# A change to a kernel

A Trainium2 kernel in raw Bass. Each change is traced through the code before it is run; then its result is given, and at the end why.

## The inputs

From the reference program:

~~~python
kernel_name = 'mk_seq_preln_d2_jaxref_r8_6b8b0d'
~~~

The reference program's inputs, by name, type and shape:

~~~text
L0_attn_x: float32 [4, 512, 128]
L0_attn_Wd_q_w: float32 [128, 64]
L0_attn_Wd_q_b: float32 [64]
L0_attn_Wu_q_w: float32 [64, 128]
L0_attn_Wu_q_b: float32 [128]
L0_attn_Wq_r_w: float32 [64, 128]
L0_attn_Wq_r_b: float32 [128]
L0_attn_Wk_r_w: float32 [128, 128]
L0_attn_Wk_r_b: float32 [128]
L0_attn_Wd_kv_w: float32 [128, 64]
L0_attn_Wd_kv_b: float32 [64]
L0_attn_Wu_k_w: float32 [64, 128]
L0_attn_Wu_k_b: float32 [128]
L0_attn_Wu_v_w: float32 [64, 128]
L0_attn_Wu_v_b: float32 [128]
L0_attn_Wo_w: float32 [128, 128]
L0_attn_Wo_b: float32 [128]
L0_ffn_Wqkv: float32 [6, 128, 3072]
L0_ffn_q_scale: float32 [6, 64]
L0_ffn_k_scale: float32 [6, 64]
L0_ffn_Wo: float32 [6, 1024, 128]
L0_ffn_ln_g: float32 [6, 128]
L0_ffn_ln_b: float32 [6, 128]
L0_ffn_W1: float32 [6, 128, 682]
L0_ffn_b1: float32 [6, 682]
L0_ffn_W2: float32 [6, 341, 128]
L0_ffn_b2: float32 [6, 128]
L1_attn_wq: float32 [128, 128]
L1_attn_bq: float32 [128]
L1_attn_wk: float32 [128, 128]
L1_attn_bk: float32 [128]
L1_attn_wv: float32 [128, 128]
L1_attn_bv: float32 [128]
L1_attn_wo: float32 [128, 128]
L1_attn_bo: float32 [128]
L1_ffn_gate_w: float32 [16, 128]
L1_ffn_w1: float32 [16, 128, 512]
L1_ffn_w2: float32 [16, 512, 128]
~~~

## The kernel

This version passes the check below. Parts that the changes do not touch are left out, as marked.

~~~python
from contextlib import ExitStack
import concourse.bass as bass
from concourse import mybir
import numpy as np
F32 = mybir.dt.float32
BF16 = mybir.dt.bfloat16
U32 = mybir.dt.uint32
I32 = mybir.dt.int32
ALU = mybir.AluOpType
ACT = mybir.ActivationFunctionType
AX = mybir.AxisListType
P = 128
BATCH, SEQ = 4, 512
TILES = SEQ // P
TOKENS = BATCH * SEQ
NT = TOKENS // P
EPS = 1e-5
AH, AD = 16, 8
HG = 4
PAIRS_A = AH // 2
UNITS = TILES * HG
PAIRQ = 2 * UNITS
GROUPS = [[(0, 0, 1, 3), (24, 1, 2, 1), (40, 1, 1, 1)], [(0, 0, 3, 1), (24, 0, 1, 2), (40, 1, 1, 1)]]
MAX_ROW = 48
SROWS = 56
SINGLES = TILES * AH
NEV = [9, 5]
ORDER = [0, 1, 3, 2]
AV = 32
DEPTH, LH, LD, WIN = 6, 16, 64, 32
PAIRS = LH // 2
INNER = LH * LD
FF = int(P * 4 * 2 / 3)
FCH = [(0, 128), (128, 128), (256, FF - 256)]
NEG = -1e30
SCALE = [float(np.sqrt(np.float32(AH + 64 + 64))), float(np.sqrt(np.float32(AD)))]
PACKED = ["L0_attn_Wd_q_w+L0_attn_Wd_kv_w", "L0_attn_Wk_r_w", "wkr_swapped", "L0_attn_Wo_w", "wo_t",
          "wq_t", "wq_swapped", "wk_t", "wk_swapped", "wv_t"]
PACKED_LOW = ["L0_attn_Wu_q_w", "L0_attn_Wu_k_w", "L0_attn_Wu_v_w", "L0_attn_Wq_r_w", "wqr_swapped"]
BIASES = ["L0_attn_Wd_q_b", "L0_attn_Wd_kv_b", "L0_attn_Wu_q_b", "L0_attn_Wu_k_b",
          "L0_attn_Wq_r_b", "bqr_swapped", "L0_attn_Wk_r_b", "bkr_swapped", "L0_attn_Wu_v_b", "L0_attn_Wo_b",
          "L1_attn_bq", "bq_swapped", "L1_attn_bk", "bk_swapped", "L1_attn_bv", "L1_attn_bo"]
NE = 16
CAP = 160
HC = CAP // 2
SLOTS = NE * CAP
class Chain:
    def __init__(self, eng, sem, start):
        self.eng, self.sem, self.value = eng, sem, start
    def link(self, ins):
        ins.then_inc(self.sem, 1)
        self.value = self.value + 1
        self.eng.wait_ge(self.sem, self.value)
def build(nc, I, out):
    with ExitStack() as ctx:
        def sb(name, shape, dt=F32):
            return ctx.enter_context(nc.sbuf_tensor(name, shape, dt))
        def sem(name):
            return ctx.enter_context(nc.semaphore(name))
        bank = ctx.enter_context(nc.psum_tensor("bank", [P, 8, 512], F32))
# ... lines 61 to 74 left out
        def pair(names, j, n=2):
            return names[:, j * P:(j + n) * P].rearrange("p (a d) -> p a d", d=P)
# ... lines 77 to 81 left out
        bias = sb("bias", [P, 16])
# ... lines 83 to 88 left out
        lb = sb("lb", [P, 10])
# ... lines 90 to 93 left out
        sqn = sb("sqn", [P, SEQ])
        xn = xc
# ... lines 96 to 144 left out
        RING = 4
# ... lines 146 to 154 left out
        disp = nc.dram_tensor("dispatch_rows", (SLOTS + TOKENS, P), F32, kind="Internal").ap()
        part_rows = nc.dram_tensor("part_rows", (BATCH, 2, 3, 2, AD, PAIRS_A * SEQ), BF16, kind="Internal").ap()
        yrow = nc.dram_tensor("expert_rows", (SLOTS, P), F32, kind="Internal").ap()
        kflat = kbuf[:, :]
        raw_of = [v[:, 0:6 * SEQ].rearrange("p (a t) -> p a t", t=SEQ) for v in (kflat, big[:, 2:4, :].rearrange("p a t -> p (a t)"))]
        def projections(a, b):
            xn, raw, v = xc_of[ORDER.index(b) % 2], raw_of[b % 2], zT[:, b, :]
            if a == 0:
                return [(wdq[:, :], xn, cq, bias[0:64, 0:1]), (wdkv[:, :], xn, ckv, bias[0:64, 1:2]),
                        (wqr[:, 0, :], cq, raw[:, 0, :], bias[:, 4:5]), (wqr[:, 1, :], cq, raw[:, 1, :], bias[:, 5:6]),
                        (wuq[:, :], cq, raw[:, 2, :], bias[:, 2:3]),
                        (wkr[:, 0, :], xn, raw[:, 3, :], bias[:, 6:7]), (wkr[:, 1, :], xn, raw[:, 4, :], bias[:, 7:8]),
                        (wuk[:, :], ckv, raw[:, 5, :], bias[:, 3:4]), (wuv[:, :], ckv, v, None)]
            return [(wq1[:, 0, :], xn, raw[:, 0, :], bias[:, 10:11]), (wq1[:, 1, :], xn, raw[:, 1, :], bias[:, 11:12]),
                    (wk1[:, 0, :], xn, raw[:, 3, :], bias[:, 12:13]), (wk1[:, 1, :], xn, raw[:, 4, :], bias[:, 13:14]),
                    (wv1[:, :], xn, v, None)]
# ... lines 171 to 174 left out
        ln_mean, ln_c, ln_sq, ln_var, ln_r, ln_i, ln_out = (
            sem(n) for n in ("ln_mean", "ln_c", "ln_sq", "ln_var", "ln_r", "ln_i", "ln_out"))
# ... lines 177 to 187 left out
        ld_s, ld_q, ld_k, ld_w, ld_f = sem("ld_s"), sem("ld_q"), sem("ld_k"), sem("ld_w"), sem("ld_f")
# ... lines 189 to 195 left out
        l_xt, l_xe, l_px, l_pc, l_mm, l_mw, l_m, l_res, l_xf, l_fn = (
            sem(n) for n in ("l_xt", "l_xe", "l_px", "l_pc", "l_mm", "l_mw", "l_m", "l_res", "l_xf", "l_fn"))
# ... lines 198 to 206 left out
        LAST = DEPTH * BATCH - 1
        def raws(i):
            return big[:, i % 2, :]
        def nrm(i):
            return small[:, 2 + i % 2, :]
        def rden(i):
            return small[:, 6, (i % 2) * LH:(i % 2 + 1) * LH]
        def probs(i):
            return sc[:, i % 2, :]
        def layer_slots(eng, slot):
            for it in range(2):
                for i in range(TILES):
                    slot(it, 0, it, i, 2)
            with eng.Fori(0, DEPTH - 1) as l:
                for j in range(2, 2 + BATCH):
                    for i in range(TILES):
                        slot(l * BATCH + j, l + j // BATCH, j % BATCH, i, 2)
            for it in (LAST - 1, LAST):
                for i in range(TILES):
                    slot(it, DEPTH - 1, it % BATCH, i, min(2, (LAST - it) * TILES + TILES - 1 - i))
        block = ctx.enter_context(nc.Block())
        def settle(eng):
            eng.sem_inc(settled, 1)
        def ln_mean_of(pe, src, b0):
            pe.matmul(bank[:, b0, :], mean_w[:, :], src, start=True, stop=True).then_inc(ln_mean, 1)
        def ln_var_of(pe, k, b1):
            pe.wait_ge(ln_sq, k + 1)
            pe.matmul(bank[:, b1, :], mean_w[:, :], sqn[:, :], start=True, stop=True).then_inc(ln_var, 1)
        def ln_centre(dve, k, src, b0):
            dve.wait_ge(ln_mean, k + 1)
            dve.tensor_tensor(xc[:, :], src, bank[:, b0, :], ALU.subtract).then_inc(ln_c, 1)
        def ln_scale(dve, k, dst):
            dve.wait_ge(ln_r, k + 1)
            dve.tensor_tensor(dst, xc[:, :], rstd[:, :], ALU.mult).then_inc(ln_out, 1)
        def ln_squares(act, k):
            act.wait_ge(ln_c, k + 1)
            act.activation(sqn[:, :], xc[:, :], ACT.Square).then_inc(ln_sq, 1)
        def ln_inverse_root(act, k, dst, src):
            act.activation(dst, src, ACT.Ln, bias=eps[:, 0:1]).then_inc(ln_i, 1)
            act.wait_ge(ln_i, k + 1)
            act.activation(dst, dst, ACT.Exp, scale=-0.5).then_inc(ln_r, 1)
        def ln_root(act, k, b1):
            act.wait_ge(ln_var, k + 1)
            ln_inverse_root(act, k, rstd[:, :], bank[:, b1, :])
        def ln_scalar(act, k, b1):
            ln_squares(act, k)
            ln_root(act, k, b1)
# ... lines 254 to 282 left out
        def norm_all_tensor(pe, base):
            pe.wait_ge(step_done, base + 1)
            for b in range(BATCH):
                ln_mean_of(pe, xT[:, b, :], b)
            for b in range(BATCH):
                pe.wait_ge(ln_sq, base + b + 1)
                pe.matmul(bank[:, 4 + b, :], mean_w[:, :], squares_all[:, b, :], start=True, stop=True).then_inc(ln_var, 1)
        def norm_all_scalar(act, base):
            for b in range(BATCH):
                act.wait_ge(ln_c, base + b + 1)
                act.activation(squares_all[:, b, :], zT[:, b, :], ACT.Square).then_inc(ln_sq, 1)
            for b in range(BATCH):
                act.wait_ge(ln_var, base + b + 1)
                ln_inverse_root(act, base + b, roots_all[:, b, :], bank[:, 4 + b, :])
        def norm_all_vector(dve, base):
            dve.wait_ge(step_done, base + 1)
            for b in range(BATCH):
                dve.wait_ge(ln_mean, base + b + 1)
                dve.tensor_tensor(zT[:, b, :], xT[:, b, :], bank[:, b, :], ALU.subtract).then_inc(ln_c, 1)
            for b in range(BATCH):
                dve.wait_ge(ln_r, base + b + 1)
                dve.tensor_tensor(zT[:, b, :], zT[:, b, :], roots_all[:, b, :], ALU.mult).then_inc(step_done, 1)
            dve.wait_ge(step_done, base + BATCH + 1)
            dve.sem_inc(ln_out, BATCH)
# ... lines 307 to 316 left out
        LOADED = 16 * len(later_loads)
        SEED, LAYER0, ATT1, MOE0 = BATCH, 2 * BATCH, (2 + DEPTH) * BATCH, (3 + DEPTH) * BATCH
        WRITTEN = 16 * 6
        STACKED = 16 * 12
        MOVED = 16 * 6
        LDF = 12 * 16
        @block.sync
        def _(sp):
# ... lines 325 to 331 left out
            def clear_rows():
                sp.wait_ge(fill_set, 1)
                for j in range(5):
                    sp.dma_start(disp[j * 512:(j + 1) * 512, :].rearrange("(p r) d -> p (r d)", r=4),
                                 xnat[:, :, :, :].rearrange("p a b d -> p (a b d)")).then_inc(m_zero, 16)
            def load_layer(l, first):
# ... lines 338 to 352 left out
                if not first:
                    sp.wait_ge(step_done, l * BATCH + LAYER0 + 1)
                    settle(sp)
                sp.dma_start(w1[:, :], I["L0_ffn_W1"][l, :, :]).then_inc(ld_f, 16)
                sp.dma_start(w2[:, 0:2, :], I["L0_ffn_W2"][l, 0:256, :].rearrange("(a p) d -> p a d", p=P)).then_inc(ld_f, 16)
                sp.dma_start(w2[0:FCH[2][1], 2, :], I["L0_ffn_W2"][l, 256:FF, :]).then_inc(ld_f, 16)
                for j, name in enumerate(("L0_ffn_ln_g", "L0_ffn_ln_b", "L0_ffn_b2")):
                    sp.dma_start(lb[:, j:j + 1], I[name][l, :].rearrange("(p o) -> p o", o=1)).then_inc(ld_f, 16)
                for j in range(6):
                    c0, n = FCH[j % 3]
                    c0 += FF * (j // 3)
                    sp.dma_start(lb[0:n, 3 + j:4 + j], I["L0_ffn_b1"][l, c0:c0 + n].rearrange("(p o) -> p o", o=1)).then_inc(ld_f, 16)
            def write_parts(a, b):
                n = a * BATCH + ORDER.index(b)
                for which in range(2):
                    sp.wait_ge((a_qf, a_kf)[which], 3 * n + 3)
                    for part in range(3):
                        sp.dma_start(part_rows[b, which, part].rearrange("r d (p t) -> p (r d) t", t=SEQ),
                                     parts_of[b % 2][:, 3 * which + part, :]).then_inc(a_scr[b % 2], 16)
# ... lines 372 to 385 left out
            def move_maxima(a, b, half):
                n = a * BATCH + b
                sp.wait_ge(a_tc, 2 * n + half + 1)
                for r in range(2):
                    for part in range(3):
                        o, h = 64 * r + MAX_ROW + part, 32 * part + 8 * half + r
                        c = ((b % 2) * PAIRS_A + 4 * half) * SEQ
                        sp.dma_start(qrow[o:o + 1, c:c + 4 * SEQ], nmT[h:h + 7:2, :]).then_inc(a_nmx, 16)
# ... lines 394 to 430 left out
        def _(pool):
# ... lines 432 to 438 left out
            def clear():
                pool.memset(nmp, 0.0).then_inc(a_clr, 1)
                for j in range(2):
                    pool.memset(va[j][:, :, :, AD + 1:], 0.0).then_inc(a_clr, 1)
                    pool.memset(va[j][:, :, :, AD:AD + 1], 1.0).then_inc(a_clr, 1)
            chp = Chain(pool, a_chp, 0)
            def values(a, b):
                n = a * BATCH + b
                pool.wait_ge(a_raw[a], (ORDER.index(b) + 1) * NEV[a])
                if b >= 2:
                    pool.wait_ge(a_pv, (n - 1) * UNITS)
                pool.tensor_copy(va[b % 2][:, :, :, 0:AD], zT[:, b, :].rearrange("p (c h d) -> p c h d", c=TILES, h=AH)).then_inc(a_vc, 1)
# ... lines 451 to 464 left out
            attention(0)
            pool.wait_ge(step_done, LAYER0 + 1)
            pool.memset(kflat, 0.0).then_inc(zeros_set, 1)
            def turn_swapped(T, i):
                pool.wait_ge(l_raw, 2 * T + 2)
                if not (isinstance(T, int) and T == 0):
                    pool.wait_ge(l_aq, T)
                    pool.wait_ge(l_ak, T)
                q4 = raws(i).rearrange("p (a h d) -> p a h d", a=2, h=LH)
                r4 = rotB.rearrange("p (a h d) -> p a h d", a=2, h=LH)
                tab = rotSl[:, i, :].rearrange("p (a d) -> p a d", a=2).unsqueeze(2).broadcast_to([P, 2, LH, LD])
                h = LD // 2
                pool.tensor_tensor(r4[:, :, :, 0:h], q4[:, :, :, h:], tab[:, :, :, 0:h], ALU.mult).then_inc(l_rb, 1)
                pool.tensor_tensor(r4[:, :, :, h:], q4[:, :, :, 0:h], tab[:, :, :, h:], ALU.mult).then_inc(l_rb, 1)
            def inverse_root(T, i):
                pool.wait_ge(l_gs, T + 1)
                settle(pool)
                ch = Chain(pool, l_chn, T * 3)
                y, s, u = nrm(i), small[:, 0, :], small[:, 4, :]
                ch.link(pool.tensor_tensor(u, y, y, ALU.mult))
                ch.link(pool.tensor_tensor(u, u, s, ALU.mult))
                ch.link(pool.tensor_tensor(u, u, three_halves.broadcast_to([P, 2 * LH]), ALU.add))
                pool.tensor_tensor(y, y, u, ALU.mult).then_inc(l_nr, 1)
            def add_keys(T, i):
                pool.wait_ge(l_ra, T + 1)
                pool.wait_ge(l_rb, 2 * T + 2)
                pool.tensor_tensor(raws(i)[:, INNER:], raws(i)[:, INNER:], rotB[:, INNER:], ALU.add).then_inc(l_ak, 1)
            def normalise(T, i):
                pool.wait_ge(l_rd, T + 1)
                p3 = probs(i).rearrange("p (h j) -> p h j", j=64)
                pool.tensor_tensor(p3, p3, rden(i).unsqueeze(2).broadcast_to([P, LH, 64]), ALU.mult).then_inc(l_pn, 1)
            def slot(it, l, b, i, ahead):
                T = it * TILES + i
                if i < TILES - 1:
                    pool.wait_ge(l_kd, T + 1)
                    settle(pool)
                    pool.tensor_copy(kw[:, (i + 1) % 2, :, 0:WIN], kw[:, i % 2, :, P:P + WIN]).then_inc(l_kh, 1)
                if ahead >= 1:
# ... lines 503 to 505 left out
                if ahead >= 2:
                    if b == BATCH - 1 and i == 2:
                        pool.wait_ge(l_tab, 3 * l + 6)
                        settle(pool)
                    turn_swapped(T + 2, (i + 2) % TILES)
            pool.wait_ge(l_tab, 3)
# ... lines 512 to 539 left out
        def _(pe):
# ... lines 541 to 548 left out
            def mean_in(a, b):
                pos = ORDER.index(b)
                if pos:
                    pe.wait_ge(ln_c, (ATT1 if a else 0) + pos)
                ln_mean_of(pe, xT[:, b, :], 6)
            def variance_in(a, b):
                k = (ATT1 if a else 0) + ORDER.index(b)
                if k > (ATT1 if a else 0):
                    pe.wait_ge(ln_r, k)
                pe.wait_ge(ln_sq, k + 1)
                pe.matmul(bank[:, 7, :], mean_w[:, :], sq_of[ORDER.index(b) % 2], start=True, stop=True).then_inc(ln_var, 1)
            def project_in(a, b, e):
# ... lines 561 to 563 left out
                if e == 0:
                    pe.wait_ge(ln_out, (ATT1 if a else 0) + pos + 1)
                if a == 0 and n == 0:
                    pe.wait_ge(ld_a, 16 * len(first_weights))
# ... lines 568 to 577 left out
            def maximum(a, b, s):
                n = a * BATCH + b
                k, r = divmod(s, 2)
                p, qt = divmod(k, TILES)
                if s % (SINGLES // 2) == 0:
                    pe.wait_ge(a_stk[b % 2][p // 4], STACKED * (n // 2 + 1))
                if n * SINGLES + s >= 2:
                    pe.wait_ge(a_mx, n * SINGLES + s - 1)
                pe.matmul(bank[:, 4 + r, :], qst[64 * r:64 * r + MAX_ROW, b % 2, p, qt * P:(qt + 1) * P],
                          kst[64 * r:64 * r + MAX_ROW, b % 2, p, :], start=True, stop=True,
                          tile_position=(64 * r, 0)).then_inc(a_s, 1)
# ... lines 589 to 614 left out
            def turn_maxima(a, b, half):
                n = a * BATCH + b
                pe.wait_ge(a_nm, 2 * n + half + 1)
                for qt in range(TILES):
                    t = pe.transpose(bank[:, 7, qt * P:(qt + 1) * P], nmp[:, qt, :], ident[:, :])
                t.then_inc(a_t, 1)
            def turn_back(a, b, qt, o):
                n = a * BATCH + b
                pe.wait_ge(a_oc, HG * (n + 1))
                for j in range(HG):
                    t = pe.transpose(bank[:, o, j * P:(j + 1) * P], oU[:, j, qt * P:(qt + 1) * P], ident[:, :])
                t.then_inc(a_ob, 1)
            def turn_out(a, b, o):
                n = a * BATCH + b
                pe.wait_ge(a_on, n * TILES + TILES)
                for qt in range(TILES):
                    t = pe.transpose(bank[:, o, qt * P:(qt + 1) * P], on[:, qt, :], ident[:, :])
                t.then_inc(a_ot, 1)
            def project_back(a, b, o):
                pe.wait_ge(a_otc, a * BATCH + b + 1)
                pe.matmul(bank[:, o, :], wo[:, a, :], oT, start=True, stop=True).then_inc(a_wo, 1)
# ... lines 636 to 679 left out
            def begin_round(a, b):
                scores_t(a, b, 0)
                scores_t(a, b, 1)
                pe.wait_ge(a_tc, 2 * (a * BATCH + b) + 1)
                turn_maxima(a, b, 1)
# ... lines 685 to 705 left out
            def project(it, l, b, i, half):
                T = it * TILES + i
# ... lines 708 to 719 left out
            def turn_keys(T, i, ahead):
                if ahead >= 1:
                    pe.wait_ge(l_raw, 2 * T + 4)
                else:
                    pe.wait_ge(l_kd, T)
                pe.wait_ge(l_yk, T + 1)
                for c in range(PAIRS):
                    t = pe.transpose(bank[:, c // 4, (c % 4) * P:(c % 4 + 1) * P],
                                     raws(i)[:, INNER + c * P:INNER + (c + 1) * P], ident[:, :])
                t.then_inc(l_tk, 1)
# ... lines 730 to 742 left out
            def scores(T, it, i):
# ... lines 744 to 750 left out
                if i >= 1:
                    pe.wait_ge(l_kh, it * (TILES - 1) + i)
                settle(pe)
                for c in range(PAIRS):
                    for r in range(2):
# ... lines 756 to 761 left out
            def turn_windows(T, b, i):
                if isinstance(T, int) and T == 0:
                    pe.wait_ge(l_e, 1)
                else:
                    pe.wait_ge(l_pc, 2 * T - 1)
                for half in range(2):
                    s = i * P + half * WIN
                    t = pe.transpose(bank[:, 4, half * P:(half + 1) * P], xs[:, b % 2, s:s + P], ident[:, :])
                t.then_inc(l_xt, 1)
            def weigh(T, i):
                p4 = sc[:, 2, :].rearrange("p (h v t) -> p h v t", h=LH, v=2)
                for half in range(2):
                    for w in range(4):
                        m = pe.matmul(bank[:, (4, 5, 2, 3)[w], :], xnat[32 * w:32 * w + 32, i % 2, half, :],
                                      p4[32 * w:32 * w + 32, :, half, :], start=(half == 0), stop=(half == 1),
                                      tile_position=(32 * w, 0), skip_group_check=True)
                        if half == 1 and w % 2 == 1:
                            m.then_inc(l_px, 1)
            def mix(l, b, part, j):
                for a in ((0, 1), (4, 5), (2, 3), (6, 7))[j]:
                    for s in range(2):
                        m = pe.matmul(bank[:, 6, part * 2 * P:(part + 1) * 2 * P], mw[:, 2 * (a % 4) + s, a // 4, :], pxs[:, part, a, s, :],
                                      start=(a == 0 and s == 0), stop=(a == PAIRS - 1 and s == 1), skip_group_check=True)
                if j == 3:
                    m.then_inc(l_m, 1)
            def weights(l, half):
                if half == 0:
                    pe.wait_ge(ld_w, 32 * l + 32)
                    settle(pe)
                for c in range(4 * half, 4 * half + 4):
                    for r in range(2):
                        m = pe.matmul(bank[:, 2 + r, (c % 4) * P:(c % 4 + 1) * P], wvt[64 * r:64 * r + 64, c, :],
                                      wol[64 * r:64 * r + 64, c, :], start=True, stop=True, tile_position=(64 * r, 0),
                                      skip_group_check=True)
                m.then_inc(l_mm, 1)
            def mean_of(j):
                pe.wait_ge(l_xf, 2 * j + 2)
                pe.wait_ge(step_done, LAYER0 + 1 + j)
                ln_mean_of(pe, xf[:, :], 7)
            def gate(j, l, n):
                c0, m = FCH[n]
                if n == 0:
                    pe.wait_ge(l_fn, j + 1)
                    pe.wait_ge(ld_f, LDF * l + LDF)
                else:
                    pe.wait_ge(f_g, 3 * j + n)
                pe.matmul(bank[0:m, 7, :], w1[:, FF + c0:FF + c0 + m], xn[:, :], start=True, stop=True).then_inc(f_h, 1)
            def plain(j, n):
                c0, m = FCH[n]
                if n == 0:
                    pe.wait_ge(f_g, 3 * j + 3)
                else:
                    pe.wait_ge(f_hd, 3 * j + n)
                pe.matmul(bank[0:m, 7, :], w1[:, c0:c0 + m], xn[:, :], start=True, stop=True).then_inc(f_h, 1)
            def ffn_out(j):
                pe.wait_ge(f_hd, 3 * j + 3)
                for n in range(3):
                    k = FCH[n][1]
                    m = pe.matmul(bank[:, 7, :], w2[0:k, n, :], hT[0:k, n, :], start=(n == 0), stop=(n == 2))
                m.then_inc(f_y, 1)
            def feed(j, l, i, point):
                if i == 3 and point == 2:
                    mean_of(j)
                if i == 3 and point == 3:
                    ln_var_of(pe, LAYER0 + j, 7)
                if i == 0 and point == 3:
                    gate(j, l, 0)
# ... lines 829 to 850 left out
            def slot(it, l, b, i, ahead):
                T = it * TILES + i
                first, second = isinstance(it, int) and it == 0, isinstance(it, int) and it == 1
                mixes = not first or i == 3
                feeds = not (first or second) or (second and i == 3)
                fed = it - (1 if i == 3 else 2)
                fl = l - (1 if (b < (1 if i == 3 else 2)) else 0)
                turn_keys(T, i, ahead)
                turn_queries(T, l, b, i)
                if feeds:
                    feed(fed, fl, i, 0)
                if mixes:
                    mixing(it, l, b, i, 0)
                if feeds:
                    feed(fed, fl, i, 1)
                scores(T, it, i)
                if ahead >= 2:
                    k = i + 2
                    for half in range(2):
                        project(it + k // TILES, l + (1 if b == BATCH - 1 and k >= TILES else 0), (b + k // TILES) % BATCH, k % TILES, half)
                if feeds:
                    feed(fed, fl, i, 2)
                if mixes:
                    mixing(it, l, b, i, 1)
                if not (first and i == 0):
# ... lines 876 to 879 left out
                    else:
                        pe.wait_ge(l_qe, T + 1)
                    settle(pe)
                    weigh(T - 1, i + 3)
                if feeds:
                    feed(fed, fl, i, 3)
                turn_windows(T, b, i)
# ... lines 887 to 889 left out
            pe.wait_ge(zeros_set, 2)
            pe.wait_ge(step_done, LAYER0 + 1)
            for T in range(2):
                for half in range(2):
# ... lines 894 to 897 left out
            N = DEPTH * BATCH * TILES
            pe.wait_ge(l_xe, N)
            pe.wait_ge(l_pt, N)
            pe.wait_ge(l_pc, 2 * N - 2)
            settle(pe)
            weigh(N - 1, 3)
            for i in range(3):
                for point in range(4):
                    feed(LAST - 1, DEPTH - 1, i, point)
                    if point in (0, 2):
                        mixing(LAST + 1, DEPTH - 1, 0, i, point // 2)
            for i in (3, 0, 1, 2):
                for point in range(4):
                    feed(LAST, DEPTH - 1, i, point)
            pe.wait_ge(x_sum, BATCH)
            attention(1)
# ... lines 914 to 929 left out
            def bring(e):
                if e >= 2:
                    pe.wait_ge(m_dc, e - 1)
                for c in range(2):
                    t = pe.transpose(bank[:, e % 2, c * HC:(c + 1) * HC], xd[:, 2 * e + c, :], ident[0:HC, 0:HC])
                t.then_inc(m_d, 1)
            def hidden(e):
                pe.wait_ge(m_dc, e + 1)
                pe.wait_ge(m_w[e % RING], 32 * (e // RING + 1))
                if e >= 2:
                    pe.wait_ge(m_hc, 2 * e - 2)
                for f in range(4):
                    m = pe.matmul(bank[:, (2, 6)[e % 2] + f // 2, (f % 2) * CAP:(f % 2 + 1) * CAP], ew1[e % RING][:, f * P:(f + 1) * P],
                                  dT[:, e % 2, :], start=True, stop=True)
                m.then_inc(m_h, 1)
# ... lines 945 to 967 left out
        def _(act):
            def squares_in(a, b):
                pos = ORDER.index(b)
                act.wait_ge(ln_c, (ATT1 if a else 0) + pos + 1)
                act.activation(sq_of[pos % 2], xc_of[pos % 2], ACT.Square).then_inc(ln_sq, 1)
            def root_in(a, b):
                pos = ORDER.index(b)
                act.wait_ge(ln_var, (ATT1 if a else 0) + pos + 1)
                ln_inverse_root(act, (ATT1 if a else 0) + pos, sq_of[pos % 2], bank[:, 7, :])
            def evict(a, b, e):
# ... lines 978 to 987 left out
                if b >= 2 and e == (5, 2)[a]:
                    act.wait_ge(a_kf, before)
                act.activation(dst, bank[0:dst.shape[0], n % 4, :], ACT.Identity, bias=shift).then_inc(a_raw[a], 1)
            def exponent(a, b, i):
                n = a * BATCH + b
                u, half = divmod(i, 2)
                if b == 0 and i == 0:
                    act.wait_ge(a_qf, 3 * n + 9)
                    act.wait_ge(a_kf, 3 * n + 9)
                act.wait_ge(a_st, n * PAIRQ + i + 1)
                if half == 0 and n * UNITS + u >= 2:
                    act.wait_ge(a_pv, n * UNITS + u - 1)
                q = 2 * (i % 2)
                act.activation(pT[:, u % 2, 2 * half:2 * half + 2, :], bank[:, q:q + 2, :], ACT.Exp).then_inc(a_p, 1)
            def take_out(a, b, j):
                n = a * BATCH + b
                if b == 0 and j == 0:
                    act.wait_ge(a_scr[1], WRITTEN * (2 * a + 2))
                act.wait_ge(a_pv, n * UNITS + (j + 1) * TILES)
                if n >= 1:
                    act.wait_ge(a_ob, n * TILES)
                act.activation(oU[:, j, :], bank[:, 6, :], ACT.Copy).then_inc(a_oc, 1)
            def take_maxima(a, b, half):
                n = a * BATCH + b
                act.wait_ge(a_t, 2 * n + half + 1)
                if 2 * n + half >= 1:
                    act.wait_ge(a_nmx, MOVED * (2 * n + half))
                act.activation(nmT, bank[:, 7, :], ACT.Copy).then_inc(a_tc, 1)
            def take_turned(a, b, o):
                n = a * BATCH + b
                act.wait_ge(a_ot, n + 1)
                if n >= 1:
                    act.wait_ge(a_wo, n)
                act.activation(oT, bank[:, o, :], ACT.Identity,
                               bias=bias[:, 8 + 6 * a:9 + 6 * a]).then_inc(a_otc, 1)
            def round_of(a, b):
                for u in range(UNITS):
# ... lines 1025 to 1069 left out
            def shifted(it, b):
                act.activation(xs[0:64, b % 2, WIN:], zT[0:64, b, :], ACT.Copy).then_inc(l_xs, 1)
                act.activation(xs[64:P, b % 2, WIN + 1:], zT[64:P, b, 0:SEQ - 1], ACT.Copy).then_inc(l_xs, 1)
            def take(T, i, half):
                act.wait_ge(l_qk, 2 * T + half + 1)
                act.activation(raws(i)[:, half * INNER:(half + 1) * INNER],
                               bank[:, 2 - 2 * half:4 - 2 * half, :].rearrange("p a t -> p (a t)"), ACT.Copy).then_inc(l_raw, 1)
            def squares(T, i):
                act.wait_ge(l_raw, 2 * T + 2)
                if not (isinstance(T, int) and T == 0):
                    act.wait_ge(l_ss, T)
                settle(act)
                act.activation(sq, raws(i), ACT.Square).then_inc(l_sq, 1)
            def guess(T, i):
                act.wait_ge(l_ss, T + 1)
                settle(act)
                act.activation(small[:, 4, :], small[:, 0, :], ACT.Ln, scale=-2.0).then_inc(l_ln, 1)
                act.wait_ge(l_ln, T + 1)
                settle(act)
                act.activation(nrm(i), small[:, 4, :], ACT.Exp, scale=-0.5).then_inc(l_gs, 1)
            def keys(T, i):
                act.wait_ge(l_tk, T + 1)
                settle(act)
                act.activation(kw[:, i % 2, :, WIN:], bank[:, 0:2, :].rearrange("p a (c t) -> p (a c) t", t=P), ACT.Copy).then_inc(l_kd, 1)
            def queries(T, i):
                act.wait_ge(l_tq, T + 1)
                act.activation(qT[:, i % 2, :, :], bank[:, 2:4, :].rearrange("p a (c t) -> p (a c) t", t=P), ACT.Copy).then_inc(l_qe, 1)
            def exponentials(T, i):
                act.wait_ge(l_e, T + 1)
                act.activation(probs(i), probs(i), ACT.Exp, scale=8.0).then_inc(l_p, 1)
            def weighed(T, it, i, half):
                if half == 0 and i % 2 == 0 and not (isinstance(it, int) and it == 0):
                    act.wait_ge(l_m, 2 * it - 1 + i // 2)
                act.wait_ge(l_px, 2 * T + half + 1)
                settle(act)
                t = (i % 2) * P + half * 64
                act.activation(pxs[:, i // 2, :, :, t:t + 64].rearrange("p c r (w t) -> p w (c r) t", w=2),
                               bank[:, 4 - 2 * half:6 - 2 * half, :].rearrange("p w (h t) -> p w h t", t=WIN), ACT.Copy).then_inc(l_pc, 1)
            def windows(T, i):
                act.wait_ge(l_xt, T + 1)
                act.activation(xnat[:, i % 2, :, :], bank[:, 4, 0:2 * P].rearrange("p (w d) -> p w d", d=P), ACT.Copy).then_inc(l_xe, 1)
            def shift_ffn(j, b):
                act.wait_ge(l_res, j + 1)
                if not (isinstance(j, int) and j == 0):
                    act.wait_ge(f_hd, 3 * j)
                settle(act)
                act.activation(xf[0:64, :], zT[0:64, b, :], ACT.Copy).then_inc(l_xf, 1)
                act.activation(xf[64:P, 1:], zT[64:P, b, 0:SEQ - 1], ACT.Copy).then_inc(l_xf, 1)
            def layer_root(j):
                act.wait_ge(ln_var, LAYER0 + j + 1)
                ln_inverse_root(act, LAYER0 + j, rstd_l, bank[:, 7, :])
            def gate(j, n):
                m = FCH[n][1]
                act.wait_ge(f_h, 6 * j + n + 1)
                act.activation(gates[0:m, n, :], bank[0:m, 7, :], ACT.Identity, bias=lb[0:m, 6 + n:7 + n]).then_inc(f_g, 1)
            def gelus(j):
                act.wait_ge(f_g, 3 * j + 3)
                settle(act)
                act.activation(gates[:, 0:2, :], gates[:, 0:2, :], ACT.Gelu).then_inc(f_ge, 1)
                act.activation(gates[0:FCH[2][1], 2, :], gates[0:FCH[2][1], 2, :], ACT.Gelu).then_inc(f_ge, 1)
                act.preload_act_table_set("natural_log_exp_and_others")
            def mixed_weights(l, half):
                act.wait_ge(l_mm, 2 * l + half + 1)
                act.activation(mw[:, 4 * half:4 * half + 4, :, :].rearrange("p c r d -> p r c d"),
                               bank[:, 2:4, :].rearrange("p r (c d) -> p r c d", d=P), ACT.Copy).then_inc(l_mw, 1)
            def slot(it, l, b, i, ahead):
                T = it * TILES + i
                first, second = isinstance(it, int) and it == 0, isinstance(it, int) and it == 1
                feeds = not (first or second)
                keys(T, i)
                queries(T, i)
                if ahead >= 1:
                    guess(T + 1, (i + 1) % 2)
                if i == 3 and not first:
                    shift_ffn(it - 1, (b - 1) % BATCH)
                if i == 1 and feeds:
                    gate(it - 2, 1)
                    gate(it - 2, 2)
                    gelus(it - 2)
                exponentials(T, i)
                if ahead >= 2:
                    take(T + 2, i % 2, 0)
                    take(T + 2, i % 2, 1)
                if i == 3 and not first:
                    ln_squares(act, LAYER0 + it - 1)
                if ahead >= 2:
                    squares(T + 2, i % 2)
                if not (first and i == 0):
                    for half in range(2):
                        weighed(T - 1, it if i else it - 1, (i - 1) % TILES, half)
                windows(T, i)
                if i == 3 and not first:
                    layer_root(it - 1)
                if i == 0 and feeds:
                    gate(it - 2, 0)
                if i == 0 and not (isinstance(it, int) and it == LAST):
                    if first or second or (isinstance(it, int) and it == 2):
                        act.wait_ge(step_done, LAYER0 + 1)
                    else:
                        act.wait_ge(step_done, LAYER0 + it - 1)
                    act.wait_ge(l_xt, 4 * it) if not first else None
                    settle(act)
                    shifted(it + 1, (b + 1) % BATCH)
                if b == 0 and i >= 2:
                    mixed_weights(l, i - 2)
            act.wait_ge(zeros_set, 2)
            act.wait_ge(init, 5)
            act.wait_ge(step_done, LAYER0 + 1)
            shifted(0, 0)
            for T in range(2):
                for half in range(2):
                    take(T, T, half)
                squares(T, T)
            guess(0, 0)
            act.wait_ge(m_zero, 5 * 16)
            layer_slots(act, slot)
            N = DEPTH * BATCH * TILES
            for half in range(2):
                weighed(N - 1, LAST, TILES - 1, half)
            for n in range(3):
                gate(LAST - 1, n)
            gelus(LAST - 1)
            shift_ffn(LAST, BATCH - 1)
            ln_squares(act, LAYER0 + LAST)
            layer_root(LAST)
            for n in range(3):
                gate(LAST, n)
            gelus(LAST)
            attention(1)
            norm_all_scalar(act, MOE0)
            act.wait_ge(m_tk, 1)
            for q in range(4):
                act.activation(xtok[:, 4 * q:4 * q + 4, :], bank[:, 3 + q, :].rearrange("p (a d) -> p a d", d=P), ACT.Copy).then_inc(m_tkc, 1)
            act.wait_ge(m_sh, 1)
            act.activation(rt[:, 1, :], rt[:, 0, :], ACT.Exp).then_inc(m_ex, 1)
            for e in range(NE):
                act.wait_ge(m_h, e + 1)
                if e >= 2:
                    act.wait_ge(m_y, e - 1)
                for r in range(2):
                    act.activation(eh[:, e % 2, r, :, :], bank[:, (2, 6)[e % 2] + r, 0:2 * CAP].rearrange("p (c t) -> p c t", c=2),
                                   ACT.Gelu_apprx_tanh).then_inc(m_hc, 1)
        def out_rows(dve, e):
            dve.wait_ge(m_y, e + 1)
            if e >= 2:
                dve.wait_ge(m_yo[e % 2], 16 * (e // 2))
            dve.tensor_copy(yo[:, e % 2, :, :], bank[0:HC, 4 + e % 2, 0:2 * P].rearrange("p (c d) -> p c d", c=2)).then_inc(m_yc, 1)
        @block.vector
        def _(dve):
            NEWTON = 2 + 3 * 3
            def inverse_root(ch, out, s):
                u = small[:, 5, :]
                ch.link(dve.tensor_scalar(s, s, 1e-24, None, ALU.max))
                ch.link(dve.tensor_scalar(out.bitcast(I32), s.bitcast(I32), -0.5, float(0x5F3759DF), ALU.mult, ALU.add))
                for _ in range(3):
                    ch.link(dve.scalar_tensor_tensor(out=u, in0=s, scalar=-0.5, in1=out, op0=ALU.mult, op1=ALU.mult))
                    ch.link(dve.tensor_tensor(u, u, out, ALU.mult))
                    ch.link(dve.scalar_tensor_tensor(out=out, in0=u, scalar=1.5, in1=out, op0=ALU.add, op1=ALU.mult))
            chd, chm = Chain(dve, a_chd, 0), Chain(dve, a_chm, 0)
            def centre_in(a, b):
                pos = ORDER.index(b)
                dve.wait_ge(ln_mean, (ATT1 if a else 0) + pos + 1)
                dve.tensor_tensor(xc_of[pos % 2], xT[:, b, :], bank[:, 6, :], ALU.subtract).then_inc(ln_c, 1)
            def scale_in(a, b):
                pos = ORDER.index(b)
                k = (ATT1 if a else 0) + pos
                dve.wait_ge(ln_r, k + 1)
                dve.tensor_tensor(xc_of[pos % 2], xc_of[pos % 2], sq_of[pos % 2], ALU.mult).then_inc(ln_out, 1)
            def largest(a, b, s):
                n = a * BATCH + b
                k, r = divmod(s, 2)
                p, qt = divmod(k, TILES)
                dve.wait_ge(a_s, n * SINGLES + s + 1)
                dve.tensor_reduce(nm[:, qt, 2 * p + r:2 * p + r + 1], bank[:, 4 + r, :], AX.X, ALU.max,
                                  negate=True).then_inc(a_mx, 1)
            def split_maxima(a, b, half):
                n = a * BATCH + b
                hs = slice(8 * half, 8 * half + 8)
                dve.wait_ge(a_mx, n * SINGLES + (half + 1) * SINGLES // 2)
                if 2 * n + half >= 1:
                    dve.wait_ge(a_t, 2 * n + half)
                chm.link(dve.tensor_copy(nmb[:, :, hs], nm[:, :, hs]))
                chm.link(dve.tensor_copy(nmp[:, :, hs], nmb[:, :, hs]))
                chm.link(dve.tensor_tensor(nmr[:, :, hs], nm[:, :, hs], nmb[:, :, hs], ALU.subtract))
                chm.link(dve.tensor_copy(nmb[:, :, hs], nmr[:, :, hs]))
                chm.link(dve.tensor_copy(nmp[:, :, 32 + 8 * half:40 + 8 * half], nmb[:, :, hs]))
                dve.tensor_tensor(nmp[:, :, 64 + 8 * half:72 + 8 * half], nmr[:, :, hs], nmb[:, :, hs], ALU.subtract).then_inc(a_nm, 1)
            def divide(a, b, qt, o):
                n = a * BATCH + b
                dve.wait_ge(a_ob, n * TILES + qt + 1)
                o4 = bank[:, o, :].rearrange("p (j g e) -> p j g e", j=HG, g=4)
                r3 = rinv[:, qt * AH:(qt + 1) * AH].rearrange("p (j g) -> p j g", j=HG)
                dve.reciprocal(r3, o4[:, :, :, AD]).then_inc(a_rc, 1)
                dve.wait_ge(a_rc, n * TILES + qt + 1)
                if n >= 1:
                    dve.wait_ge(a_ot, n)
                dve.tensor_tensor(on[:, qt, :].rearrange("p (j g d) -> p j g d", g=4, d=AD), o4[:, :, :, 0:AD],
                                  r3.unsqueeze(3).broadcast_to([P, HG, 4, AD]), ALU.mult).then_inc(a_on, 1)
            def residual_of(a, b, o):
                dve.wait_ge(a_wo, a * BATCH + b + 1)
                dve.scalar_tensor_tensor(out=xT[:, b, :], in0=bank[:, o, :], scalar=bias[:, 9 + 6 * a:10 + 6 * a],
                                         in1=xT[:, b, :], op0=ALU.add, op1=ALU.add).then_inc(step_done, 1)
            def first_maxima(a):
                for s in range(SINGLES):
# ... lines 1274 to 1323 left out
            def square_sums(T, i):
                ch = Chain(dve, l_chr, T)
                dve.wait_ge(l_sq, T + 1)
                if not (isinstance(T, int) and T == 0):
                    dve.wait_ge(l_nr, T)
                settle(dve)
                ch.link(dve.tensor_reduce(ss, sq.rearrange("p (h d) -> p h d", d=LD), AX.X, ALU.add))
                dve.tensor_scalar(ss, ss, 1e-24, -0.5, ALU.max, ALU.mult).then_inc(l_ss, 1)
            def turn_plain(T, i):
                dve.wait_ge(l_rb, 2 * T + 2)
                r4 = raws(i).rearrange("p (a h d) -> p a h d", a=2, h=LH)
                dve.tensor_tensor(r4, r4, rotCl[:, i % TILES, :].rearrange("p (a d) -> p a d", a=2).unsqueeze(2).broadcast_to([P, 2, LH, LD]),
                                  ALU.mult).then_inc(l_ra, 1)
            def add_queries(T, i):
                dve.wait_ge(l_ra, T + 1)
                dve.tensor_tensor(raws(i)[:, 0:INNER], raws(i)[:, 0:INNER], rotB[:, 0:INNER], ALU.add).then_inc(l_aq, 1)
            def scaled(T, i, half):
                if half == 0:
                    dve.wait_ge(l_nr, T + 1)
                    dve.wait_ge(l_aq, T + 1)
                else:
                    dve.wait_ge(l_ak, T + 1)
                r3 = raws(i)[:, half * INNER:(half + 1) * INNER].rearrange("p (h d) -> p h d", d=LD)
                dve.tensor_tensor(r3, r3, nrm(i)[:, half * LH:(half + 1) * LH].unsqueeze(2).broadcast_to([P, LH, LD]),
                                  ALU.mult).then_inc((l_yq, l_yk)[half], 1)
            def softmax(T, i):
                dve.wait_ge(l_s, T + 1)
                s3 = bank[:, 4:6, :].rearrange("p a (h j) -> p (a h) j", j=64)
                dve.tensor_reduce(u_mx, s3, AX.X, ALU.max).then_inc(l_mx, 1)
                dve.wait_ge(l_mx, T + 1)
                if not (isinstance(T, int) and T < 2):
                    dve.wait_ge(l_pt, T - 1)
                settle(dve)
                dve.tensor_tensor(probs(i).rearrange("p (h j) -> p h j", j=64), s3,
                                  u_mx.unsqueeze(2).broadcast_to([P, LH, 64]), ALU.subtract).then_inc(l_e, 1)
            def sums(T, i):
                dve.wait_ge(l_p, T + 1)
                dve.tensor_reduce(u_den, probs(i).rearrange("p (h j) -> p h j", j=64), AX.X, ALU.add).then_inc(l_dn, 1)
                dve.wait_ge(l_dn, T + 1)
                if not (isinstance(T, int) and T < 2):
                    dve.wait_ge(l_pn, T - 1)
                settle(dve)
                dve.reciprocal(rden(i), u_den).then_inc(l_rd, 1)
            def turn_probs(T, i):
                if not (isinstance(T, int) and T == 0):
                    dve.wait_ge(l_px, 2 * T)
                dve.wait_ge(l_pn, T + 1)
                settle(dve)
                dve.transpose(sc[:, 2, :], probs(i)).then_inc(l_pt, 1)
            def tables(l):
                dve.wait_ge(ld_s, 32 * l + 32)
                h = LD // 2
                qk2 = qks[:, :, :]
                dve.tensor_tensor(rotCl[:, :, :].rearrange("p c (a d) -> p c a d", a=2), rotC[:, :, :].rearrange("p c (a d) -> p c a d", a=2),
                                  qk2.unsqueeze(1).broadcast_to([P, TILES, 2, LD]), ALU.mult).then_inc(l_tab, 1)
                for lo in range(2):
                    o, s = (slice(0, h), slice(h, LD)) if lo == 0 else (slice(h, LD), slice(0, h))
                    last = dve.tensor_tensor(rotSl[:, :, :].rearrange("p c (a d) -> p c a d", a=2)[:, :, :, o],
                                             rotS[:, :, :].rearrange("p c (a d) -> p c a d", a=2)[:, :, :, o],
                                             qk2[:, :, s].unsqueeze(1).broadcast_to([P, TILES, 2, h]), ALU.mult)
                    last.then_inc(l_tab, 1)
                dve.wait_ge(l_tab, 3 * l + 3)
                settle(dve)
            def residual(j, b):
                dve.wait_ge(l_m, 2 * j + 2)
                dve.tensor_tensor(zT[:, b, :], bank[:, 6, :], zT[:, b, :], ALU.add).then_inc(l_res, 1)
            def centre(j):
                dve.wait_ge(l_xf, 2 * j + 2)
                ln_centre(dve, LAYER0 + j, xf[:, :], 7)
            def scale_norm(j, l):
                dve.wait_ge(ln_r, LAYER0 + j + 1)
                dve.tensor_tensor(sqn[:, :], xc[:, :], rstd_l, ALU.mult).then_inc(ln_out, 1)
                dve.wait_ge(ln_out, LAYER0 + j + 1)
                dve.wait_ge(ld_f, LDF * l + LDF)
                settle(dve)
                dve.tensor_scalar(xn[:, :], sqn[:, :], lb[:, 0:1], lb[:, 1:2], ALU.mult, ALU.add).then_inc(l_fn, 1)
            def hidden(j, n):
                m = FCH[n][1]
                dve.wait_ge(f_h, 6 * j + n + 4)
                dve.wait_ge(f_ge, 2 * j + (1, 1, 2)[n])
                dve.scalar_tensor_tensor(out=hT[0:m, n, :], in0=bank[0:m, 7, :], scalar=lb[0:m, 3 + n:4 + n],
                                         in1=gates[0:m, n, :], op0=ALU.add, op1=ALU.mult).then_inc(f_hd, 1)
            def ffn_end(j, b):
                dve.wait_ge(f_y, j + 1)
                dve.scalar_tensor_tensor(out=zT[:, b, :], in0=bank[:, 7, :], scalar=lb[:, 2:3],
                                         in1=zT[:, b, :], op0=ALU.add, op1=ALU.add).then_inc(step_done, 1)
            def slot(it, l, b, i, ahead):
                T = it * TILES + i
                first, second = isinstance(it, int) and it == 0, isinstance(it, int) and it == 1
                feeds = not (first or second)
                more = not (isinstance(l, int) and l == DEPTH - 1)
                if ahead >= 1:
                    square_sums(T + 1, (i + 1) % 2)
                if not (first and i == 0):
                    turn_probs(T - 1, (i - 1) % 2)
                if ahead >= 1:
                    turn_plain(T + 1, (i + 1) % TILES)
                    add_queries(T + 1, (i + 1) % 2)
                if b == BATCH - 1 and i == 2 and more:
                    tables(l + 1)
                if i == 2 and feeds:
                    hidden(it - 2, 2)
                softmax(T, i)
                if i == 0 and feeds:
                    scale_norm(it - 2, l - (1 if b < 2 else 0))
                if ahead >= 1:
                    scaled(T + 1, (i + 1) % 2, 0)
                if i == 3 and not first:
                    centre(it - 1)
                sums(T, i)
                if ahead >= 1:
                    scaled(T + 1, (i + 1) % 2, 1)
                if i == 1 and feeds:
                    hidden(it - 2, 0)
                    hidden(it - 2, 1)
                if i == 2 and feeds:
                    ffn_end(it - 2, (b - 2) % BATCH)
                if i == 2 and not first:
                    residual(it - 1, (b - 1) % BATCH)
            dve.wait_ge(step_done, LAYER0 + 1)
            tables(0)
            square_sums(0, 0)
# ... lines 1446 to 1449 left out
            layer_slots(dve, slot)
            turn_probs(DEPTH * BATCH * TILES - 1, 1)
            scale_norm(LAST - 1, DEPTH - 1)
            for n in range(3):
                hidden(LAST - 1, n)
            ffn_end(LAST - 1, BATCH - 2)
            residual(LAST, BATCH - 1)
            centre(LAST)
            scale_norm(LAST, DEPTH - 1)
            for n in range(3):
                hidden(LAST, n)
            ffn_end(LAST, BATCH - 1)
            with dve.Fori(0, BATCH) as b:
                dve.wait_ge(step_done, ATT1 + 1)
                dve.tensor_tensor(xT[:, b, :], xT[:, b, :], zT[:, b, :], ALU.add).then_inc(x_sum, 1)
            dve.wait_ge(x_sum, BATCH)
            attention(1)
            norm_all_vector(dve, MOE0)
            def g3(j):
                return rt[:, j, :].rearrange("p (i e) -> p i e", e=NE)
            def bc(v):
                return v.unsqueeze(2).broadcast_to([P, NT, NE])
            def per_e(j):
                return moe_c[:, j, :].unsqueeze(1).broadcast_to([P, NT, NE])
# ... lines 1474 to 1483 left out
            dve.wait_ge(m_ex, 1)
            ch.link(dve.tensor_reduce(sume, g3(1), AX.X, ALU.add))
            ch.link(dve.reciprocal(prob, sume))
            ch.link(dve.memset(rt[:, 4, 0:NE], 0.0))
            dve.wait_ge(m_cum, 1)
            for i in range(1, NT):
                ch.link(dve.tensor_tensor(rt[:, 4, i * NE:(i + 1) * NE], rt[:, 4, (i - 1) * NE:i * NE],
                                          bank[:, 0, (i - 1) * NE:i * NE], ALU.add))
            ch.link(dve.tensor_tensor(rt[:, 5, :], rt[:, 4, :], bank[:, 7, 0:256], ALU.add))
            ch.link(dve.tensor_tensor(rt[:, 6, :], rt[:, 5, :], rt[:, 3, :], ALU.mult))
            ch.link(dve.tensor_reduce(r1, g3(6), AX.X, ALU.add))
            ch.link(dve.tensor_tensor(g3(7), g3(5), per_e(1), ALU.add))
            ch.link(dve.tensor_tensor(rt[:, 2, :], rt[:, 7, :], rt[:, 3, :], ALU.mult))
            ch.link(dve.tensor_reduce(s1, g3(2), AX.X, ALU.add))
            ch.link(dve.tensor_scalar(keep, r1, float(CAP), None, ALU.is_le))
            ch.link(dve.tensor_tensor(wgt, keep, prob, ALU.mult))
            ch.link(dve.tensor_tensor(r1, s1, moe_c[:, 2, :], ALU.subtract))
            ch.link(dve.tensor_tensor(r1, r1, keep, ALU.mult))
            ch.link(dve.tensor_tensor(r1, r1, moe_c[:, 2, :], ALU.add))
            dve.tensor_copy(idx[:, 0, :], r1).then_inc(m_idx, 1)
            ch.link(dve.tensor_tensor(s1, s1, keep, ALU.mult))
# ... lines 1505 to 1513 left out
            for q in range(4):
                dve.wait_ge(m_xo, q + 1)
                dve.wait_ge(m_g, 16 * NT)
                for i in range(4 * q, 4 * q + 4):
                    last = dve.scalar_tensor_tensor(out=fin[:, i, :], in0=gat[:, i, :], scalar=wgt[:, i:i + 1],
                                                    in1=bank[:, (6, 7, 0, 1)[q], (i % 4) * P:(i % 4 + 1) * P],
                                                    op0=ALU.mult, op1=ALU.add)
                last.then_inc(m_fin, 1)
def constants():
# ... lines 1523 to 1545 left out
    power = ((pos - SEQ // 2) / f(WIN // 2)).astype(f)
    scale = (base[None, :].astype(np.float64) ** power[:, None].astype(np.float64)).astype(f).astype(np.float64)
    tabs = []
    for t, sign in ((np.cos(fr), (1, 1)), (np.sin(fr), (-1, 1))):
        full = []
        for s in (scale, 1.0 / scale):
            full.append(np.concatenate([sign[0] * t * s, sign[1] * t * s], 1))
        tabs.append(np.concatenate(full, 1).reshape(TILES, P, 2 * LD).transpose(1, 0, 2).astype(f))
# ... lines 1554 to 1562 left out
    c["c_maskr"] = np.tile(m, (1, PAIRS)).astype(f)
# ... lines 1564 to 1570 left out
def kernel(**inputs):
# ... lines 1572 to 1598 left out
    for name, v in a.items():
        arrays[f"in_{name}"] = v
        aps[name] = nc.dram_tensor(f"in_{name}", v.shape, mybir.dt.from_np(v.dtype), kind="ExternalInput").ap()
    out = nc.dram_tensor("out_0", (BATCH, SEQ, P), F32, kind="ExternalOutput").ap()
# ... lines 1603 to 1606 left out
~~~

## The check

Each version is built for the chip and then run in the instruction-level simulator with its race detector on. The run must end, and the outputs must be finite and agree with the reference within bounds. A version can fail by a data race, a semaphore race, a deadlock, NaN or inf, wrong values, a read of memory that it has not written, or a refusal by the build. The simulator fills memory that was never written with NaN and refuses most reads of bytes that still belong to an earlier tile.

## Change 1, to the kernel above

~~~diff
--- before.py
+++ after.py
@@ -1118,6 +1118,11 @@
             def layer_root(j):
                 act.wait_ge(ln_var, LAYER0 + j + 1)
                 ln_inverse_root(act, LAYER0 + j, rstd_l, bank[:, 7, :])
+            def affine(j, l):
+                act.wait_ge(ln_out, LAYER0 + j + 1)
+                act.wait_ge(ld_f, LDF * l + LDF)
+                settle(act)
+                act.activation(xn[:, :], sqn[:, :], ACT.Identity, scale=lb[:, 0:1], bias=lb[:, 1:2]).then_inc(l_fn, 1)
             def gate(j, n):
                 m = FCH[n][1]
                 act.wait_ge(f_h, 6 * j + n + 1)
@@ -1161,6 +1166,7 @@
                 if i == 3 and not first:
                     layer_root(it - 1)
                 if i == 0 and feeds:
+                    affine(it - 2, l - (1 if b < 2 else 0))
                     gate(it - 2, 0)
                 if i == 0 and not (isinstance(it, int) and it == LAST):
                     if first or second or (isinstance(it, int) and it == 2):
@@ -1186,12 +1192,14 @@
             N = DEPTH * BATCH * TILES
             for half in range(2):
                 weighed(N - 1, LAST, TILES - 1, half)
+            affine(LAST - 1, DEPTH - 1)
             for n in range(3):
                 gate(LAST - 1, n)
             gelus(LAST - 1)
             shift_ffn(LAST, BATCH - 1)
             ln_squares(act, LAYER0 + LAST)
             layer_root(LAST)
+            affine(LAST, DEPTH - 1)
             for n in range(3):
                 gate(LAST, n)
             gelus(LAST)
@@ -1393,10 +1401,6 @@
             def scale_norm(j, l):
                 dve.wait_ge(ln_r, LAYER0 + j + 1)
                 dve.tensor_tensor(sqn[:, :], xc[:, :], rstd_l, ALU.mult).then_inc(ln_out, 1)
-                dve.wait_ge(ln_out, LAYER0 + j + 1)
-                dve.wait_ge(ld_f, LDF * l + LDF)
-                settle(dve)
-                dve.tensor_scalar(xn[:, :], sqn[:, :], lb[:, 0:1], lb[:, 1:2], ALU.mult, ALU.add).then_inc(l_fn, 1)
             def hidden(j, n):
                 m = FCH[n][1]
                 dve.wait_ge(f_h, 6 * j + n + 4)
~~~

### Trace

1. The diff, hunk by hunk.
 - ACT gains `affine(j, l)`: it waits on `ln_out` and `ld_f`, reads `sqn`, `lb[:, 0:1]`, `lb[:, 1:2]`, writes `xn`, increments `l_fn`.
 - ACT `slot`, `i == 0 and feeds`: `affine(it - 2, ...)` goes before `gate(it - 2, 0)`, after `windows(T, i)`.
 - ACT tail: `affine(LAST - 1, ...)` before its three gates, `affine(LAST, ...)` after `layer_root(LAST)`.
 - DVE `scale_norm` loses the waits on `ln_out` and `ld_f`, the settle, and the `tensor_scalar` that wrote `xn` and incremented `l_fn`.

2. Operands. `affine` is Identity over [128, 512] F32 SBUF with two `[P, 1]` pointer operands. The Trainium skill's ScalarE page gives `func(scale * in + bias)` with scale and bias allowed as per-partition pointers. The arithmetic matches `sqn * g + b`, so this is legal and equal in meaning.

3. Does `xn` alias something still in use? `xn = xc`, so `affine` overwrites what DVE reads in `dve.tensor_tensor(sqn[:, :], xc[:, :], rstd_l, ALU.mult).then_inc(ln_out, 1)`. `act.wait_ge(ln_out, LAYER0 + j + 1)` orders that. For j=0 the value is 8+0+1 = 9; for j=LAST=23 it is 32 = ATT1. The next `xc` write is `centre(j + 1)`, behind `ln_mean`, which PE issues after its `gate` and `plain` reads for j; matmuls complete in order. Closed.

4. Is `sqn` overwritten too early? The next writer is `ln_squares` on ACT, behind `ln_c` of the next batch. That follows PE's `mean_of`, itself after PE's wait on `l_fn` for j. Closed by `pe.wait_ge(l_fn, j + 1)`.

5. Do the removed DVE waits leave `lb` exposed? `hidden` waits on `f_h` for a PE matmul issued after `pe.wait_ge(ld_f, LDF * l + LDF)`. `ffn_end` waits on `f_y`, later still. Reloading `lb` needs `step_done` from `ffn_end`, which follows `affine` through `l_fn`. The new `ld_f` wait therefore cannot see the next layer's increments. Closed.

6. Can ACT reach `affine` before PE needs `l_fn`? The first use is it=2, i=0, T=8; `feeds` is true on all engines. ACT's order in that slot is keys, queries, guess, exponentials, take twice, squares, weighed(7) twice, `windows(T, i)`, then `affine(0, ...)`.
 `windows` begins with `act.wait_ge(l_xt, T + 1)`, here `l_xt >= 9`.

7. Who raises `l_xt` to 9? `turn_windows` on PE ends with `t.then_inc(l_xt, 1)`, once per slot. T=0 to 7 gives 8, which agrees with ACT's own `act.wait_ge(l_xt, 4 * it)` = 8 at it=2. The ninth comes from `turn_windows(8, b, 0)`.

8. PE's order at T=8 ends with
 `feed(fed, fl, i, 3)` and then `turn_windows(T, b, i)`.
 With i=0, `fed = it - 2 = 0`, and `feed` runs `if i == 0 and point == 3: gate(j, l, 0)`. For n=0 that is `pe.wait_ge(l_fn, j + 1)`, i.e. `l_fn >= 1`, before the matmul. PE cannot issue `turn_windows(8)` until it passes.

9. Who can raise `l_fn` from 0 to 1? Before the change it was DVE's `tensor_scalar` in `scale_norm(0)`, reached after `softmax(8)` with no need of `l_xt`. Now the increment is in ACT's `affine(0)`, which stands after `windows(8)`. The chain is:
 - PE waits for `l_fn >= 1` and holds `turn_windows(8)`;
 - ACT waits for `l_xt >= 9` in `windows(8)` and holds `affine(0)`.
 Each engine executes its own stream in order, so neither wait can be met.

10. Could an omitted line supply either increment? Parts of `feed` and PE `slot` (829-850, 876-879, 887-889) are left out. The printed counts T+1 and 4*it leave no spare `l_xt` increment, and `l_fn` served exactly one increment per j from the removed instruction. The old `gate(it - 2, 0)` on ACT in that place was harmless, since its `f_h` came from PE before `turn_windows` with `l_fn` from DVE.

11. The tail. `affine(LAST - 1)` follows `weighed(N - 1)`, whose `l_px` comes from PE's `weigh(N - 1, 3)` before the tail feeds; `affine(LAST)` follows `layer_root(LAST)`, fed by DVE and PE. No cycle shows there, but the tail is never reached.

12. Weighing: data ordering and semaphore values of the moved work hold. The placement after `windows` closes a PE/ACT cycle at T=8 on every schedule, before any output is written. The forecast is a deadlock in the third batch iteration of the layer loop.

Verdict before the run: it deadlocks (chance of passing: 3 in 100).

### Result

The version deadlocked.

~~~text
DeadlockException: Deadlock detected!
simulate(): machine quiescent with 7 timeline(s) still parked — deadlock:
  Core 0: ACT waits for PE, PE waits for ACT.
  The program has branches, so an instruction said to be still to come may never run.
  Core 0: ACT is stuck at I-10783 (Activation, kernel.py:1110): l_xt (Sem190) is 8 and must be >= 9. PE I-4704 (Matmult, kernel.py:769) would add 1, but comes 4 instructions after I-15726, where PE is stuck; 23 more instructions would add to it.
  Core 0: PE is stuck at I-15726 (FusedRegOps, just before kernel.py:808): l_fn (Sem199) is 0 and must be >= 1. ACT I-10793 (Activation, kernel.py:1125) would add 1, but comes 4 instructions after I-10783, where ACT is stuck; 7 more instructions would add to it.
  Core 0: PL is stuck at I-1045 (EventSemaphore, just before kernel.py:501): l_kd (Sem179) is 9 and must be >= 10. ACT I-10741 (Activation, kernel.py:1093) adds 1 on each pass of its loop, and ACT is stuck in that loop at I-10783; 23 more instructions would add to it.
  Core 0: DVE is stuck at I-13654 (TensorReduce, kernel.py:1360): l_s (Sem182) is 9 and must be >= 10. PE I-4666 (Matmult, kernel.py:757) adds 1 on each pass of its loop, and PE is stuck in that loop at I-15726; 23 more instructions would add to it.
  Core 0: SP is stuck at I-317 (EventSemaphore, just before kernel.py:351): l_qk (Sem162) is 22 and must be >= 32. PE I-4669 (Matmult, kernel.py:717) adds 1 on each pass of its loop, and PE is stuck in that loop at I-15726; 43 more instructions would add to it.
~~~

## Trying a fix

Steps 6 to 9 found this: ACT stuck with l_xt at 8 of 9, PE stuck with l_fn at 0 of 1. The repair must raise l_fn before `windows(T, i)` waits; immediately ahead of it, after both `weighed` calls, needs only earlier PE work.

~~~diff
--- before.py
+++ after.py
@@ -1163,9 +1163,10 @@
                     for half in range(2):
                         weighed(T - 1, it if i else it - 1, (i - 1) % TILES, half)
+                if i == 0 and feeds:
+                    affine(it - 2, l - (1 if b < 2 else 0))
                 windows(T, i)
                 if i == 3 and not first:
                     layer_root(it - 1)
                 if i == 0 and feeds:
-                    affine(it - 2, l - (1 if b < 2 else 0))
                     gate(it - 2, 0)
                 if i == 0 and not (isinstance(it, int) and it == LAST):
~~~

At T=8 DVE raises `ln_out` after `softmax(8)`, whose scores PE issues before the gate. ACT can then run `affine(0)`, PE passes `l_fn >= 1` and issues `turn_windows(8)`. The `weighed` waits need only `weigh(7)`, also before the gate. The tail order shows no cycle. Remaining risk lies in a left-out alias of `xc`, `sqn` or `lb`, or a hidden race; the printed chains order their reads and writes, so passing is likely. Chance of passing: 90 in 100.

The patched version passed the check.

The run confirms that raising `l_fn` ahead of `windows` ends the deadlock; the patched version was not run on a chip. The patch cures the fault and keeps the whole move to ACT. "The repair must raise `l_fn` before `windows(T, i)` waits" is too strict: by the printed code, issuing PE's `turn_windows` before `feed(fed, fl, i, 3)` would also break this cycle (untested). "needs only earlier PE work" is false: `affine` also waits for DVE's `ln_out` and for `ld_f`.

## Why change 1 failed

Each engine meets its waits in program order, so an increment must not stand behind a wait whose producer waits for that increment. The order is in the code, and the Trainium skill's page "TensorE: Matmul & The Clock Gate" agrees: ScalarE is strict FIFO and TensorE pulls only LDWEIGHTS ahead. Before the change DVE's `scale_norm` raised `l_fn`, independently of `windows`. A chip would hang too (not run).

The trace in hindsight. The forecast of the deadlock was right, and steps 7 to 9 decided it. Step 10 leaned on left-out parts of `feed` and `slot` for there being no other increment; the message settles that doubt, since it puts the next increment of each semaphore behind the other engine's wait. Step 12 names the place loosely: `it` = 2 is the third batch iteration overall, but the first inside `Fori`, since `layer_slots` runs `it` = 0 and 1 ahead of that loop. The ordering claims of steps 3 to 5 and the tail in step 11 were not reached in the failing run. The patched version keeps the same `affine` body and the same tail calls, and the simulator accepted them.

To carry over. When work that raises a semaphore moves to another engine, list the waits ahead of its new place on that engine, and check that no producer of those waits stands, directly or through the waits of other engines, behind the wait the moved increment serves.
